# Phase-one input loading on the sync queue: order of the opening DMAs, earlier loading of the next batch's context, and a peeled last batch in the sync engine's loop

A Trainium2 kernel in raw Bass, reviewed for correctness before it was run.

## The reference

~~~python
import numpy as np
import jax
import jax.numpy as jnp
def _softmax(x, axis=-1):
    return jax.nn.softmax(x, axis=axis)
def _gelu(x):
    return jax.nn.gelu(x, approximate=True)
def _silu(x):
    return jax.nn.silu(x)
def _sigmoid(x):
    return jax.nn.sigmoid(x)
def _layernorm(x, axis=-1, eps=1e-05):
    m = jnp.mean(x, axis=axis, keepdims=True)
    v = jnp.var(x, axis=axis, keepdims=True)
    return (x - m) / jnp.sqrt(v + eps)
def _scatter_add(tgt, idx, src, axis=0):
    return tgt.at[idx].add(src)
def _segment_sum(src, seg, n):
    return jax.ops.segment_sum(src, seg, n)
kernel_name = 'mk_flamingo_gated_d1_seqx_r2_793fd1'
def setup_inputs(seed: int=0):
    np.random.seed(seed)
    _w = jnp.asarray
    def _rec_inputs():
        import jax
        import jax.numpy as jnp
        _rk = jax.random.key(seed)
        x = 4.136e-05 + 0.9999 * jax.random.normal(jax.random.fold_in(_rk, 1), (4, 1024, 1024), jnp.float32)
        _lenS = 1024 - jax.random.randint(jax.random.fold_in(_rk, 7), (4,), 0, max(1, 1024 // 4) + 1, jnp.int32)
        _lenS2 = 1024 - jax.random.randint(jax.random.fold_in(_rk, 8), (4,), 0, max(1, 1024 // 4) + 1, jnp.int32)
        _ctx_1024P = jax.random.normal(jax.random.fold_in(_rk, 11), (4, 16, 512), jnp.float32)
        _ctx_1024c = jax.random.dirichlet(jax.random.fold_in(_rk, 511), 0.3 * jnp.ones((16,), jnp.float32), (4, 1024))
        _ctx_1024t = jnp.einsum('bsk,bkd->bsd', _ctx_1024c, _ctx_1024P)
        _ctx_1024t = _ctx_1024t * jax.lax.rsqrt(jnp.mean(jnp.square(_ctx_1024t)) + 1e-12) * 0.953939
        ctx_1024 = -0.000292821 + 1.00034 * (_ctx_1024t + 0.3 * jax.random.normal(jax.random.fold_in(_rk, 611), (4, 1024, 512), jnp.float32))
        _g = jax.random.normal(jax.random.fold_in(_rk, 9001), (2, 1), jnp.float32)
        _g = jnp.sign(_g) * jnp.maximum(jnp.abs(_g), 1.0) + (_g == 0) * 1.0
        g_xattn = _g[0]
        g_ffn = _g[1]
        return (x, ctx_1024, g_xattn, g_ffn)
    x, ctx_1024, g_xattn, g_ffn = _rec_inputs()
    def _L0_xattn_setup():
        import jax, jax.numpy as jnp
        import numpy as np
        import math
        B, L, DM = (2, 1024, 512)
        DS, DC, EXP = (16, 4, 2)
        DI = EXP * DM
        DR = math.ceil(DM / 16)
        DT_MIN, DT_MAX, DT_FLOOR = (0.001, 0.1, 0.0001)
        def _ssm_forward(hidden_states, z, in_proj_w, conv_w, conv_b, x_proj_w, dt_proj_w, dt_proj_b, A_log, D):
            b = hidden_states.shape[0]
            x = jnp.einsum('ed,bld->bel', in_proj_w, hidden_states)
            xp = jnp.pad(x, ((0, 0), (0, 0), (DC - 1, 0)))
            xc = jax.lax.conv_general_dilated(xp, conv_w[:, None, :], window_strides=(1,), padding='VALID', dimension_numbers=('NCH', 'OIH', 'NCH'), feature_group_count=DI)
            u = jax.nn.silu(xc + conv_b[None, :, None])
            x_dbl = jnp.einsum('ke,bel->bkl', x_proj_w, u)
            dt_lo = x_dbl[:, :DR]
            Bm = x_dbl[:, DR:DR + DS]
            Cm = x_dbl[:, DR + DS:]
            delta = jax.nn.softplus(jnp.einsum('er,brl->bel', dt_proj_w, dt_lo) + dt_proj_b[None, :, None])
            A = -jnp.exp(A_log)
            def step(state, xs):
                d_t, B_t, C_t, u_t = xs
                dA = jnp.exp(d_t[..., None] * A)
                state = state * dA + (d_t * u_t)[..., None] * B_t[:, None, :]
                y_t = jnp.einsum('ben,bn->be', state, C_t)
                return (state, y_t)
            xs = (jnp.moveaxis(delta, -1, 0), jnp.moveaxis(Bm, -1, 0), jnp.moveaxis(Cm, -1, 0), jnp.moveaxis(u, -1, 0))
            state0 = jnp.zeros((b, DI, DS), delta.dtype)
            _, ys = jax.lax.scan(step, state0, xs)
            y = jnp.moveaxis(ys, 0, -1)
            y = y + D[None, :, None] * u
            y = y * jax.nn.silu(z)
            return jnp.swapaxes(y, 1, 2)
        key = jax.random.key(seed)
        ks = jax.random.split(key, 8)
        hidden_states = jax.random.normal(ks[0], (B, L, DM), jnp.float32)
        z = jax.random.normal(ks[1], (B, DI, L), jnp.float32)
        in_proj_w = jax.random.normal(ks[2], (DI, DM), jnp.float32) * DM ** (-0.5)
        conv_w = jax.random.normal(ks[3], (DI, DC), jnp.float32) * DC ** (-0.5)
        conv_b = jnp.zeros((DI,), jnp.float32)
        x_proj_w = jax.random.normal(ks[4], (DR + 2 * DS, DI), jnp.float32) * DI ** (-0.5)
        dt_std = DR ** (-0.5)
        dt_proj_w = jax.random.uniform(ks[5], (DI, DR), jnp.float32, -dt_std, dt_std)
        dt = jnp.exp(jax.random.uniform(ks[6], (DI,), jnp.float32) * (math.log(DT_MAX) - math.log(DT_MIN)) + math.log(DT_MIN))
        dt = jnp.clip(dt, DT_FLOOR)
        dt_proj_b = dt + jnp.log(-jnp.expm1(-dt))
        A_log = jnp.log(jnp.broadcast_to(jnp.arange(1, DS + 1, dtype=jnp.float32), (DI, DS)))
        D = jnp.ones((DI,), jnp.float32)
        return dict(hidden_states=hidden_states, z=z, in_proj_w=in_proj_w, conv_w=conv_w, conv_b=conv_b, x_proj_w=x_proj_w, dt_proj_w=dt_proj_w, dt_proj_b=dt_proj_b, A_log=A_log, D=D)
    _L0_xattn_all = _L0_xattn_setup()
    _L0_xattn_in = {k: v for k, v in _L0_xattn_all.items() if k in ('in_proj_w', 'conv_w', 'conv_b', 'x_proj_w', 'dt_proj_w', 'dt_proj_b', 'A_log', 'D')}
    del _L0_xattn_all
    def _L0_ffn_setup():
        import jax, jax.numpy as jnp
        import numpy as np
        E = 32
        K = 4
        G = 4
        TG = 2
        H = 1024
        F = 512
        FS = 1024
        SCALE = 2.0
        B, S = (2, 512)
        N = B * S
        CAP = 2 * (N * K // E)
        def _gate(x, gate_w, gate_bias):
            logits = x @ gate_w.T
            scores = jax.nn.sigmoid(logits)
            sc = scores + gate_bias
            n = x.shape[0]
            grp = sc.reshape(n, G, E // G)
            group_scores = jax.lax.top_k(grp, 2)[0].sum(-1)
            _, gidx = jax.lax.top_k(group_scores, TG)
            gmask = jnp.zeros((n, G), sc.dtype).at[jnp.arange(n)[:, None], gidx].set(1.0)
            smask = jnp.repeat(gmask, E // G, axis=1)
            tmp = jnp.where(smask > 0, sc, 0.0)
            _, topk_idx = jax.lax.top_k(tmp, K)
            topk_w = jnp.take_along_axis(scores, topk_idx, axis=1)
            topk_w = topk_w / (topk_w.sum(-1, keepdims=True) + 1e-20)
            return (topk_idx, topk_w * SCALE)
        def _moe(x, topk_idx, topk_w, w1, w2, w3):
            n = x.shape[0]
            flat_e = topk_idx.reshape(-1)
            oh = jax.nn.one_hot(flat_e, E, dtype=jnp.int32)
            pos = (jnp.cumsum(oh, axis=0) * oh).sum(-1) - 1
            keep = pos < CAP
            slot = jnp.where(keep, pos, CAP)
            x_rep = jnp.repeat(x, K, axis=0)
            buf = jnp.zeros((E, CAP, H), x.dtype).at[flat_e, slot].set(x_rep, mode='drop')
            h = jax.nn.silu(jnp.einsum('ech,ehf->ecf', buf, w1)) * jnp.einsum('ech,ehf->ecf', buf, w3)
            ob = jnp.einsum('ecf,efh->ech', h, w2)
            y = ob[flat_e, jnp.minimum(slot, CAP - 1)]
            y = jnp.where(keep[:, None], y, 0.0)
            return (y.reshape(n, K, H) * topk_w[:, :, None]).sum(1)
        key = jax.random.key(seed)
        ks = jax.random.split(key, 9)
        w = 0.02
        return {'hidden_states': jax.random.normal(ks[0], (B, S, H), jnp.float32), 'gate_w': jax.random.normal(ks[1], (E, H), jnp.float32) * w, 'gate_bias': jax.random.normal(ks[2], (E,), jnp.float32) * w, 'w1': jax.random.normal(ks[3], (E, H, F), jnp.float32) * w, 'w2': jax.random.normal(ks[4], (E, F, H), jnp.float32) * w, 'w3': jax.random.normal(ks[5], (E, H, F), jnp.float32) * w, 'shared_gate': jax.random.normal(ks[6], (H, FS), jnp.float32) * w, 'shared_up': jax.random.normal(ks[7], (H, FS), jnp.float32) * w, 'shared_down': jax.random.normal(ks[8], (FS, H), jnp.float32) * w}
    _L0_ffn_all = _L0_ffn_setup()
    _L0_ffn_in = {k: v for k, v in _L0_ffn_all.items() if k in ('gate_w', 'gate_bias', 'w1', 'w2', 'w3', 'shared_gate', 'shared_up', 'shared_down')}
    del _L0_ffn_all
    return {'x': x, 'ctx_1024': ctx_1024, 'g_xattn': g_xattn, 'g_ffn': g_ffn, 'L0_xattn_in_proj_w': _L0_xattn_in['in_proj_w'], 'L0_xattn_conv_w': _L0_xattn_in['conv_w'], 'L0_xattn_conv_b': _L0_xattn_in['conv_b'], 'L0_xattn_x_proj_w': _L0_xattn_in['x_proj_w'], 'L0_xattn_dt_proj_w': _L0_xattn_in['dt_proj_w'], 'L0_xattn_dt_proj_b': _L0_xattn_in['dt_proj_b'], 'L0_xattn_A_log': _L0_xattn_in['A_log'], 'L0_xattn_D': _L0_xattn_in['D'], 'L0_ffn_gate_w': _L0_ffn_in['gate_w'], 'L0_ffn_gate_bias': _L0_ffn_in['gate_bias'], 'L0_ffn_w1': _L0_ffn_in['w1'], 'L0_ffn_w2': _L0_ffn_in['w2'], 'L0_ffn_w3': _L0_ffn_in['w3'], 'L0_ffn_shared_gate': _L0_ffn_in['shared_gate'], 'L0_ffn_shared_up': _L0_ffn_in['shared_up'], 'L0_ffn_shared_down': _L0_ffn_in['shared_down']}
def reference(x, ctx_1024, g_xattn, g_ffn, L0_xattn_in_proj_w, L0_xattn_conv_w, L0_xattn_conv_b, L0_xattn_x_proj_w, L0_xattn_dt_proj_w, L0_xattn_dt_proj_b, L0_xattn_A_log, L0_xattn_D, L0_ffn_gate_w, L0_ffn_gate_bias, L0_ffn_w1, L0_ffn_w2, L0_ffn_w3, L0_ffn_shared_gate, L0_ffn_shared_up, L0_ffn_shared_down):
    import jax
    import jax.numpy as jnp
    def _L0_xattn_ref(hidden_states, z, in_proj_w, conv_w, conv_b, x_proj_w, dt_proj_w, dt_proj_b, A_log, D):
        import jax, jax.numpy as jnp
        import numpy as np
        import math
        B, L, DM = (2, 1024, 512)
        DS, DC, EXP = (16, 4, 2)
        DI = EXP * DM
        DR = math.ceil(DM / 16)
        DT_MIN, DT_MAX, DT_FLOOR = (0.001, 0.1, 0.0001)
        def _ssm_forward(hidden_states, z, in_proj_w, conv_w, conv_b, x_proj_w, dt_proj_w, dt_proj_b, A_log, D):
            b = hidden_states.shape[0]
            x = jnp.einsum('ed,bld->bel', in_proj_w, hidden_states)
            xp = jnp.pad(x, ((0, 0), (0, 0), (DC - 1, 0)))
            xc = jax.lax.conv_general_dilated(xp, conv_w[:, None, :], window_strides=(1,), padding='VALID', dimension_numbers=('NCH', 'OIH', 'NCH'), feature_group_count=DI)
            u = jax.nn.silu(xc + conv_b[None, :, None])
            x_dbl = jnp.einsum('ke,bel->bkl', x_proj_w, u)
            dt_lo = x_dbl[:, :DR]
            Bm = x_dbl[:, DR:DR + DS]
            Cm = x_dbl[:, DR + DS:]
            delta = jax.nn.softplus(jnp.einsum('er,brl->bel', dt_proj_w, dt_lo) + dt_proj_b[None, :, None])
            A = -jnp.exp(A_log)
            def step(state, xs):
                d_t, B_t, C_t, u_t = xs
                dA = jnp.exp(d_t[..., None] * A)
                state = state * dA + (d_t * u_t)[..., None] * B_t[:, None, :]
                y_t = jnp.einsum('ben,bn->be', state, C_t)
                return (state, y_t)
            xs = (jnp.moveaxis(delta, -1, 0), jnp.moveaxis(Bm, -1, 0), jnp.moveaxis(Cm, -1, 0), jnp.moveaxis(u, -1, 0))
            state0 = jnp.zeros((b, DI, DS), delta.dtype)
            _, ys = jax.lax.scan(step, state0, xs)
            y = jnp.moveaxis(ys, 0, -1)
            y = y + D[None, :, None] * u
            y = y * jax.nn.silu(z)
            return jnp.swapaxes(y, 1, 2)
        return _ssm_forward(hidden_states, z, in_proj_w, conv_w, conv_b, x_proj_w, dt_proj_w, dt_proj_b, A_log, D)
    def _L0_ffn_ref(hidden_states, gate_w, gate_bias, w1, w2, w3, shared_gate, shared_up, shared_down):
        import jax, jax.numpy as jnp
        import numpy as np
        E = 32
        K = 4
        G = 4
        TG = 2
        H = 1024
        F = 512
        FS = 1024
        SCALE = 2.0
        B, S = (2, 512)
        N = B * S
        CAP = 2 * (N * K // E)
        def _gate(x, gate_w, gate_bias):
            logits = x @ gate_w.T
            scores = jax.nn.sigmoid(logits)
            sc = scores + gate_bias
            n = x.shape[0]
            grp = sc.reshape(n, G, E // G)
            group_scores = jax.lax.top_k(grp, 2)[0].sum(-1)
            _, gidx = jax.lax.top_k(group_scores, TG)
            gmask = jnp.zeros((n, G), sc.dtype).at[jnp.arange(n)[:, None], gidx].set(1.0)
            smask = jnp.repeat(gmask, E // G, axis=1)
            tmp = jnp.where(smask > 0, sc, 0.0)
            _, topk_idx = jax.lax.top_k(tmp, K)
            topk_w = jnp.take_along_axis(scores, topk_idx, axis=1)
            topk_w = topk_w / (topk_w.sum(-1, keepdims=True) + 1e-20)
            return (topk_idx, topk_w * SCALE)
        def _moe(x, topk_idx, topk_w, w1, w2, w3):
            n = x.shape[0]
            flat_e = topk_idx.reshape(-1)
            oh = jax.nn.one_hot(flat_e, E, dtype=jnp.int32)
            pos = (jnp.cumsum(oh, axis=0) * oh).sum(-1) - 1
            keep = pos < CAP
            slot = jnp.where(keep, pos, CAP)
            x_rep = jnp.repeat(x, K, axis=0)
            buf = jnp.zeros((E, CAP, H), x.dtype).at[flat_e, slot].set(x_rep, mode='drop')
            h = jax.nn.silu(jnp.einsum('ech,ehf->ecf', buf, w1)) * jnp.einsum('ech,ehf->ecf', buf, w3)
            ob = jnp.einsum('ecf,efh->ech', h, w2)
            y = ob[flat_e, jnp.minimum(slot, CAP - 1)]
            y = jnp.where(keep[:, None], y, 0.0)
            return (y.reshape(n, K, H) * topk_w[:, :, None]).sum(1)
        b, s, h = hidden_states.shape
        x = hidden_states.reshape(-1, h)
        topk_idx, topk_w = _gate(x, gate_w, gate_bias)
        out = _moe(x, topk_idx, topk_w, w1, w2, w3)
        shared = jax.nn.silu(x @ shared_gate) * (x @ shared_up) @ shared_down
        return (out + shared).reshape(b, s, h)
    x = x + jnp.tanh(g_xattn[0]) * _L0_xattn_ref(ctx_1024, _layernorm(x, axis=-1), L0_xattn_in_proj_w, L0_xattn_conv_w, L0_xattn_conv_b, L0_xattn_x_proj_w, L0_xattn_dt_proj_w, L0_xattn_dt_proj_b, L0_xattn_A_log, L0_xattn_D)
    x = x + jnp.tanh(g_ffn[0]) * _L0_ffn_ref(_layernorm(x, axis=-1), L0_ffn_gate_w, L0_ffn_gate_bias, L0_ffn_w1, L0_ffn_w2, L0_ffn_w3, L0_ffn_shared_gate, L0_ffn_shared_up, L0_ffn_shared_down)
    return x
_drawn_inputs = setup_inputs
def setup_inputs(seed=0):
    import zlib
    import numpy as np
    out = dict(_drawn_inputs(seed))
    spreads = {'L0_xattn_conv_b': (0.0, 0.1), 'L0_xattn_D': (1.0, 0.2)}
    factors = {'L0_xattn_dt_proj_w': 4.68}
    for name, (base, spread) in spreads.items():
        noise = np.random.default_rng([zlib.crc32(name.encode()), seed]).standard_normal(out[name].shape)
        drawn = base * np.exp(spread * noise) if base else spread * noise
        out[name] = jnp.asarray(drawn.astype(out[name].dtype))
    for name, factor in factors.items():
        out[name] = (out[name] * factor).astype(out[name].dtype)
    return out
~~~

## The kernel before

This version passed the check below.

Parts that the change does not touch are left out, as marked.

~~~python
from contextlib import ExitStack
import concourse.bass as bass
from concourse import mybir
P = 128
B, L, DM = 4, 1024, 512
DI, NST, DR, DC = 1024, 16, 32, 4
H, F, FS = 1024, 512, 1024
NE, TOPK, NG, TG = 32, 4, 4, 2
CAP = 2 * (2 * 512 * TOPK // NE)
NT = B * L
SCALE, EPS = 2.0, 1e-5
ET = DI // P
KD = DM // P
KH = H // P
TT = NT // P
ST = NE * CAP // P
TPE = CAP // P
HB = 512
NEWTON = 3
ROOT = 3 + 3 * NEWTON
CHOICE = 21
ROUTE = CHOICE + 5
DROPPED = 1 << 16
ALU = mybir.AluOpType
ACT = mybir.ActivationFunctionType
F32 = mybir.dt.float32
F32R = mybir.dt.float32r
I32 = mybir.dt.int32
U32 = mybir.dt.uint32
AX = mybir.AxisListType.X
def after(eng, sem, value):
    if isinstance(value, int):
        if value > 0:
            eng.wait_ge(sem, value)
    else:
        assert value.min_val > 0
        eng.wait_ge(sem, value)
def turns(eng, n, body, last=False, first=1):
    for i in range(first):
        body(i)
    with eng.Fori(first, n - last) as i:
        body(i)
    if last:
        body(n - 1)
class Semaphores(list):
    def __init__(self, nc, ctx):
        self.nc = nc
        ctx.callback(self.give_back)
    def give_back(self):
        self.nc.clear_and_free_semaphores(self)
        self.nc.all_engine_barrier()
    def __call__(self, name):
        self.append(self.nc.alloc_semaphore(name))
        return self[-1]
class Steps:
    def __init__(self, eng, sem, per):
        self.eng, self.sem, self.per, self.n, self.turn = eng, sem, per, 0, 0
    def start(self, turn):
        self.turn, self.n = turn, 0
    def resume(self, turn, n):
        self.turn, self.n = turn, n
    def end(self):
        assert self.n == self.per, (self.n, self.per)
    def then(self, ins, gate=None):
        ins.then_inc(self.sem, 1)
        self.n += 1
        self.eng.wait_ge(self.sem, self.turn * self.per + self.n)
        if gate is not None:
            self.eng.sem_inc(gate, 1)
def inverse_root(st, dve, y, var, tmp):
    st.then(dve.tensor_scalar(tmp[:, 0:1], var, EPS, None, ALU.add))
    st.then(dve.tensor_scalar(tmp[:, 1:2].bitcast(I32), tmp[:, 0:1].bitcast(I32), 1, None, ALU.arith_shift_right))
    st.then(dve.tensor_scalar(y.bitcast(I32), tmp[:, 1:2].bitcast(I32), -1.0, float(0x5F3759DF), ALU.mult, ALU.add))
    for _ in range(NEWTON):
        st.then(dve.scalar_tensor_tensor(out=tmp[:, 1:2], in0=y, scalar=y, in1=tmp[:, 0:1], op0=ALU.mult, op1=ALU.mult))
        st.then(dve.tensor_scalar(tmp[:, 1:2], tmp[:, 1:2], -0.5, 1.5, ALU.mult, ALU.add))
        st.then(dve.tensor_tensor(y, y, tmp[:, 1:2], ALU.mult))
def mamba_inputs(nc, io, dr):
    with ExitStack() as ctx:
        sb = lambda name, shape, dt=F32: ctx.enter_context(nc.sbuf_tensor(name, shape, dt))
        sem = Semaphores(nc, ctx)
        DT, LOG, SR = ET + 2, ET + 4, 4
        w_in = sb("w_in", [P, KD, DI])
        w_x = sb("w_x", [P, ET, DR + 2 * NST])
        w_dt = sb("w_dt", [DR, DI])
        conv_w = sb("conv_w", [P, ET, DC])
        conv_b = sb("conv_b", [P, ET])
        dt_b = sb("dt_b", [P, ET])
        a_neg = sb("a_neg", [P, ET, NST + 1])
        ctxT = sb("ctxT", [P, 2 * KD * L])
        xpad = sb("xpad", [P, 2, L + DC])
        conv = sb("conv", [P, 2, L])
        u = sb("u", [P, 2 * ET * L])
        xd = sb("xd", [DR + 2 * NST, L])
        ebuf = sb("ebuf", [P, SR, L])
        rbuf = sb("rbuf", [P, SR, L])
        lbuf = sb("lbuf", [P, SR, L])
        cbuf = sb("cbuf", [P, 2, L])
        xz = sb("xz", [P, 2, L])
        stats = sb("stats", [P, 12])
        mv = sb("mv", [P, 2])
        rstd = sb("rstd", [P, 2, 2])
        root = sb("root", [P, 2])
        psX = [ctx.enter_context(nc.psum_tensor(f"psX{i}", [P, L], F32)) for i in range(2)]
        psT = ctx.enter_context(nc.psum_tensor("psT", [P, L], F32))
        psD = ctx.enter_context(nc.psum_tensor("psD", [DR + 2 * NST, L], F32))
        s_w = sem("p1_weights")
        s_first = sem("p1_first_operands")
        s_w2 = sem("p1_in_proj_rest")
        s_ctx = sem("p1_ctx_loaded")
        s_pad0 = sem("p1_padding_zero")
        s_psx = sem("p1_psum_full")
        s_pad = sem("p1_xpad_full")
        s_conv = sem("p1_conv_done")
        s_u = sem("p1_u_ready")
        s_xp = sem("p1_xproj_done")
        s_xd = sem("p1_xd_ready")
        s_xdst = sem("p1_xd_stored")
        s_dt = sem("p1_step_sizes")
        s_abs = sem("p1_abs_done")
        s_exp = sem("p1_exp_done")
        s_ln = sem("p1_ln_done")
        s_cor = sem("p1_correction")
        s_lc = sem("p1_log1p")
        s_dl = sem("p1_delta")
        s_du = sem("p1_du")
        s_st = [sem(f"p1_delta_stored{i}") for i in range(SR)]
        s_ust = [sem(f"p1_u_stored{i}") for i in range(ET)]
        s_xz = [sem(f"p1_xz_loaded{i}") for i in range(2)]
        s_z = sem("p1_z_stats")
        s_sz = sem("p1_gate")
        s_szst = [sem(f"p1_gate_stored{i}") for i in range(2)]
        s_ch = sem("p1_dve_steps")
        s_gate = sem("p1_dve_gate")
        s_a = sem("p1_a")
        s_a2 = sem("p1_a2")
        s_ast = sem("p1_a_stored")
        s_cst = sem("p1_correction_steps")
        block = ctx.enter_context(nc.Block())
        def behind(b, et, lag):
            b, et = b + (et - lag) // ET, (et - lag) % ET
            if isinstance(b, int) and not 0 <= b < B:
                return None
            return b, et, b * ET + et
        def steps(eng, body):
            def batch(b):
                for et in range(ET):
                    body(b, et)
            batch(0)
            batch(1)
            with eng.Fori(2, B) as b:
                batch(b)
            batch(B)
            batch(B + 1)
        def on_tile(b, et, lag, do):
            tile = behind(b, et, lag)
            if tile is not None:
                do(*tile)
        def u_at(b, et, start=0, size=L):
            return u[:, bass.ds(((b % 2) * ET + et) * L + start, size)]
        def tail(q):
            return isinstance(q, int) and q >= B * ET - LOG
        def times_u(eng, b, et, q):
            eng.wait_ge(s_dl, q + 1)
            after(eng, s_du, q)
            eng.tensor_tensor(ebuf[:, et % SR, :], rbuf[:, et % SR, :], u_at(b, et), ALU.mult).then_inc(s_du, 1)
        @block.sync
        def _(sp):
            w_src = io["w_in"].rearrange("(k p) e -> p k e", p=P)
            ctx_src = io["ctxT"].rearrange("b (k p) l -> b p k l", p=P)
            ctx_at = lambda b: ctxT[:, bass.ds((b % 2) * KD * L, KD * L)].rearrange("p (k l) -> p k l", k=KD)
            sp.dma_start(w_in[:, :, 0:HB], w_src[:, :, 0:HB]).then_inc(s_first, 16)
            sp.dma_start(ctx_at(0)[:, :, 0:HB], ctx_src[0][:, :, 0:HB]).then_inc(s_first, 16)
            sp.dma_start(ctx_at(0)[:, :, HB:L], ctx_src[0][:, :, HB:L]).then_inc(s_ctx, 16)
            def load_ctx(b):
                after(sp, s_psx, (b - 1) * ET)
                sp.dma_start(ctx_at(b), ctx_src[b]).then_inc(s_ctx, 16)
            for dst, src in ((w_x[:], io["w_x"].rearrange("(t p) k -> p t k", p=P)), (w_dt[:], io["w_dt"]),
                             (conv_w[:], io["conv_w"].rearrange("(t p) k -> p t k", p=P)),
                             (conv_b[:], io["conv_b"]), (dt_b[:], io["dt_b"]),
                             (a_neg[:], io["a_log_d"].rearrange("(t p) k -> p t k", p=P))):
                sp.dma_start(dst, src).then_inc(s_w, 16)
            sp.dma_start(w_in[:, :, HB:DI], w_src[:, :, HB:DI]).then_inc(s_w2, 16)
            def load_x(b, et, q):
                after(sp, s_szst[et % 2], (b * (ET // 2) + et // 2) * 16)
                sp.dma_start(xz[:, et % 2, :], io["x"][b, et * P:(et + 1) * P, :]).then_inc(s_xz[et % 2], 16)
            def store_gate(b, et, q):
                sp.wait_ge(s_sz, q + 1)
                sp.dma_start(dr["sz"][q], xz[:, et % 2, :]).then_inc(s_szst[et % 2], 16)
            def store_u(b, et, q):
                sp.wait_ge(s_u, q + 1)
                sp.dma_start(dr["u"][q], u_at(b, et)).then_inc(s_ust[et], 16)
            def store_bc(b):
                sp.wait_ge(s_xd, b + 1)
                for c in range(2):
                    sp.dma_start(dr["bc"][b, :, c, :], xd[DR + c * NST:DR + (c + 1) * NST, :]).then_inc(s_xdst, 16)
            def store_steps(b, et, q):
                sp.wait_ge(s_dl, q + 1)
                sp.dma_start(dr["dl"][q], rbuf[:, et % SR, :]).then_inc(s_st[et % SR], 16)
                sp.wait_ge(s_du, q + 1)
                sp.dma_start(dr["du"][q], ebuf[:, et % SR, :]).then_inc(s_st[et % SR], 16)
            def step(b, et):
                if et == 0 and not (isinstance(b, int) and not 0 < b < B):
                    load_ctx(b)
                on_tile(b, et, 0, load_x)
                on_tile(b, et, 1, store_gate)
                on_tile(b, et, 2, store_u)
                if et == 4 and not (isinstance(b, int) and not 0 < b <= B):
                    store_bc(b - 1)
                on_tile(b, et, LOG + 2, store_steps)
            steps(sp, step)
            sp.wait_ge(s_a2, 1)
            sp.dma_start(dr["a"].rearrange("t p n -> p t n"), a_neg[:]).then_inc(s_ast, 16)
            sp.wait_ge(s_ast, 16)
            sp.wait_ge(s_xdst, 32 * B)
            for s in s_ust:
                sp.wait_ge(s, 16 * B)
            for s in s_st:
                sp.wait_ge(s, 32 * B * ET // SR)
            for s in s_szst:
                sp.wait_ge(s, 16 * B * ET // 2)
        @block.tensor
        def _(pe):
            pe.wait_ge(s_first, 32)
            def in_proj(b, et, q):
                start = isinstance(b, int) and b == 0
                if et == 0 and not start:
                    pe.wait_ge(s_ctx, b * 16 + 16)
                if start and et == HB // P:
                    pe.wait_ge(s_w2, 16)
                after(pe, s_pad, q - 1)
                for hb in range(2):
                    if start and et == 0 and hb == 1:
                        pe.wait_ge(s_ctx, 16)
                    for k in range(KD):
                        mm = pe.matmul(psX[et % 2][:, hb * HB:(hb + 1) * HB], w_in[:, k, et * P:(et + 1) * P],
                                       ctxT[:, bass.ds((b % 2) * KD * L + k * L + hb * HB, HB)],
                                       start=(k == 0), stop=(k == KD - 1))
                mm.then_inc(s_psx, 1)
            def dt_proj(b, et, q):
                if et == 0:
                    pe.wait_ge(s_xd, b + 1)
                after(pe, s_abs, q)
                for hb in range(2):
                    mm = pe.matmul(psT[:, hb * HB:(hb + 1) * HB], w_dt[:, et * P:(et + 1) * P],
                                   xd[0:DR, hb * HB:(hb + 1) * HB], start=True, stop=True)
                mm.then_inc(s_dt, 1)
            def x_proj(b, et, q):
                pe.wait_ge(s_u, q + 1)
                if et == 0:
                    after(pe, s_xd, b)
                for hb in range(2):
                    mm = pe.matmul(psD[:, hb * HB:(hb + 1) * HB], w_x[:, et, :], u_at(b, et, hb * HB, HB),
                                   start=(et == 0), stop=(et == ET - 1))
                mm.then_inc(s_xp, 1)
            def step(b, et):
                on_tile(b, et, 0, in_proj)
                if isinstance(b, int) and b == 0 and et == 1:
                    pe.wait_ge(s_w, 16 * 6)
                on_tile(b, et, DT, dt_proj)
                on_tile(b, et, 2, x_proj)
            steps(pe, step)
        @block.scalar
        def _(act):
            act.wait_ge(s_w, 16 * 6)
            act.activation(a_neg[:, :, 0:NST], a_neg[:, :, 0:NST], ACT.Exp).then_inc(s_a, 1)
            act.wait_ge(s_pad0, 1)
            def low_rank(b):
                act.wait_ge(s_xp, b * ET + ET)
                after(act, s_xdst, b * 32)
                act.activation(xd[:, :], psD[:, :], ACT.Copy).then_inc(s_xd, 1)
            def u_silu(b, et, q):
                act.wait_ge(s_conv, q + 1)
                after(act, s_ust[et], b * 16)
                after(act, s_du, q - 2 * ET + 2)
                act.activation(u_at(b, et), conv[:, et % 2, :], ACT.Silu).then_inc(s_u, 1)
            def z_silu(b, et, q):
                act.wait_ge(s_z, q + 1)
                act.activation(xz[:, et % 2, :], xz[:, et % 2, :], ACT.Silu, bias=rstd[:, et % 2, 1:2],
                               scale=rstd[:, et % 2, 0:1]).then_inc(s_sz, 1)
            def pad(b, et, q):
                act.wait_ge(s_psx, q + 1)
                after(act, s_conv, q - 1)
                act.activation(xpad[:, et % 2, DC - 1:DC - 1 + L], psX[et % 2][:, :], ACT.Copy).then_inc(s_pad, 1)
            def softplus(b, et, q):
                act.wait_ge(s_dt, q + 1)
                after(act, s_st[et % SR], (b * (ET // SR) + et // SR) * 32)
                act.activation(rbuf[:, et % SR, :], psT[:, :], ACT.Relu, bias=dt_b[:, et:et + 1])
                act.activation(ebuf[:, et % SR, :], psT[:, :], ACT.Abs, bias=dt_b[:, et:et + 1]).then_inc(s_abs, 1)
                if et % 2:
                    act.wait_ge(s_abs, q + 1)
                    for e in (et - 1, et):
                        act.activation(ebuf[:, e % SR, :], ebuf[:, e % SR, :], ACT.Exp, scale=-1.0).then_inc(s_exp, 1)
                    act.wait_ge(s_exp, q + 1)
                    after(act, s_dl, q - SR + 1)
                    for e in (et - 1, et):
                        act.activation(lbuf[:, e % SR, :], ebuf[:, e % SR, :], ACT.Ln, bias=1.0).then_inc(s_ln, 1)
            def step(b, et):
                if et == 2 and not (isinstance(b, int) and not 0 < b <= B):
                    low_rank(b - 1)
                on_tile(b, et, 0, pad)
                on_tile(b, et, 1, u_silu)
                on_tile(b, et, 0, z_silu)
                on_tile(b, et, DT, softplus)
            steps(act, step)
        @block.vector
        def _(dve):
            dve.memset(xpad[:, :, 0:DC - 1], 0.0).then_inc(s_pad0, 1)
            st = Steps(dve, s_ch, 5 + ROOT)
            cs = Steps(dve, s_cst, 1)
            def gate_stats(b, et, q):
                st.start(q)
                dve.wait_ge(s_xz[et % 2], (b * (ET // 2) + et // 2) * 16 + 16)
                dve.bn_stats(stats[:, 0:6], xz[:, et % 2, 0:HB])
                st.then(dve.bn_stats(stats[:, 6:12], xz[:, et % 2, HB:L]), s_gate)
                st.then(dve.bn_aggr(mv[:, :], stats[:, :]))
                after(dve, s_sz, q - 1)
                inverse_root(st, dve, rstd[:, et % 2, 0:1], mv[:, 1:2], root)
                dve.scalar_tensor_tensor(out=rstd[:, et % 2, 1:2], in0=mv[:, 0:1], scalar=-1.0,
                                         in1=rstd[:, et % 2, 0:1], op0=ALU.mult, op1=ALU.mult).then_inc(s_z, 1)
            def convolve(b, et, q):
                dve.wait_ge(s_pad, q + 1)
                after(dve, s_u, q - 1)
                c = conv[:, et % 2, :]
                st.then(dve.tensor_scalar(c, xpad[:, et % 2, 0:L], conv_w[:, et, 0:1], conv_b[:, et:et + 1],
                                          ALU.mult, ALU.add))
                for k in range(1, DC - 1):
                    st.then(dve.scalar_tensor_tensor(out=c, in0=xpad[:, et % 2, k:k + L], scalar=conv_w[:, et, k:k + 1],
                                                     in1=c, op0=ALU.mult, op1=ALU.add))
                dve.scalar_tensor_tensor(out=c, in0=xpad[:, et % 2, DC - 1:DC - 1 + L],
                                         scalar=conv_w[:, et, DC - 1:DC], in1=c, op0=ALU.mult,
                                         op1=ALU.add).then_inc(s_conv, 1)
                st.end()
            def correction(b, et, q):
                cs.start(q)
                dve.wait_ge(s_exp, q + 1)
                after(dve, s_lc, q - 1)
                c = cbuf[:, et % 2, :]
                cs.then(dve.tensor_scalar(c, ebuf[:, et % SR, :], 1.0, 1.0, ALU.add, ALU.subtract))
                dve.tensor_tensor(c, ebuf[:, et % SR, :], c, ALU.subtract).then_inc(s_cor, 1)
            def step(b, et):
                on_tile(b, et, 0, gate_stats)
                if isinstance(b, int) and b == 0 and et == 0:
                    dve.wait_ge(s_a, 1)
                    dve.tensor_scalar(a_neg[:, :, 0:NST], a_neg[:, :, 0:NST], -1.0, None, ALU.mult).then_inc(s_a2, 1)
                on_tile(b, et, LOG, correction)
                on_tile(b, et, LOG + 1, lambda b, et, q: times_u(dve, b, et, q) if tail(q) else None)
                on_tile(b, et, 0, convolve)
            steps(dve, step)
        @block.gpsimd
        def _(pool):
            def delta(b, et, q):
                pool.wait_ge(s_ln, q + 1)
                pool.wait_ge(s_cor, q + 1)
                e = et % SR
                pool.tensor_tensor(lbuf[:, e, :], lbuf[:, e, :], cbuf[:, et % 2, :], ALU.add).then_inc(s_lc, 1)
                pool.wait_ge(s_lc, q + 1)
                pool.tensor_tensor(rbuf[:, e, :], rbuf[:, e, :], lbuf[:, e, :], ALU.add).then_inc(s_dl, 1)
                if not tail(q):
                    times_u(pool, b, et, q)
            steps(pool, lambda b, et: on_tile(b, et, LOG, delta))
def selective_scan(nc, io, dr):
    with ExitStack() as ctx:
        sb = lambda name, shape, dt=F32: ctx.enter_context(nc.sbuf_tensor(name, shape, dt))
        sem = Semaphores(nc, ctx)
        NU = B * ET
        HR, IR = 4, 4
        HALF = ET // 2
        GATED, SPREAD, COPIED, SKIPPED = 1, (3, 6), 10, 10
        ident = sb("ident2", [P, P])
        skip = sb("skip", [P, P])
        gate = sb("gate2", [P, 1])
        bc = sb("bc", [P, NST, 2, L])
        ad = sb("ad", [P, 2, NST + 1])
        dl = sb("dl", [P, 2, L])
        du = sb("du", [P, 2, L])
        ut = sb("ut", [P, L])
        sz = sb("szt", [P, L])
        xl = sb("xl", [P, ET, P])
        xo = sb("xo", [P, ET, P])
        dbu = sb("dbu", [P, IR, L])
        h = sb("h", [P, HR, L])
        hc = sb("hc", [P, 2, L])
        yt = sb("yt", [P, L])
        da = [ctx.enter_context(nc.psum_tensor(f"da{i}", [P, L], F32)) for i in range(2)]
        psy = ctx.enter_context(nc.psum_tensor("psy", [P, L], F32))
        pst = ctx.enter_context(nc.psum_tensor("pst", [P, ET, P], F32))
        s_c = sem("p2_constants")
        s_gate = sem("p2_gate")
        s_bc = [sem(f"p2_bc_loaded{n}") for n in range(NST)]
        s_ld = [sem(f"p2_unit_loaded{i}") for i in range(2)]
        s_ut = sem("p2_u_loaded")
        s_szl = sem("p2_silu_loaded")
        s_xl = sem("p2_x_loaded")
        s_xst = sem("p2_x1_stored")
        s_da = sem("p2_decay")
# ... lines 397 to 406 left out
        def _(sp):
# ... lines 408 to 417 left out
            for n in range(NST):
                load_bc(0, n)
                if n == NST // 2:
                    sp.dma_start(ut[:], dr["u"][0]).then_inc(s_ut, 16)
            def batch(b):
                for et in range(ET):
                    i = b * ET + et
                    known = isinstance(b, int)
                    first, final, last_batch = known and i == 0, known and i == NU - 1, known and b == B - 1
                    after(sp, s_scan, i * NST)
                    if not final:
                        load_steps(i + 1, (et + 1) % 2)
                    for n in range(NST):
# ... lines 431 to 433 left out
                        if n == SPREAD[1]:
                            after(sp, s_tr, 2 * i)
                            sp.dma_start(xl[:], io["x"][b].rearrange("(t p) (e c) -> e p t c", p=P, c=P)[et])\
                                .then_inc(s_xl, 16)
                        if n == COPIED and not first:
# ... lines 439 to 442 left out
                        if et == ET - 1 and not last_batch:
                            sp.wait_ge(s_hc, i * NST + n + 1)
                            load_bc(b + 1, n)
            turns(sp, B, batch, last=True)
            store(NU - 1, B - 1, ET - 1)
            sp.wait_ge(s_xst, 16 * NU)
        @block.scalar
        def _(act):
            act.dma_start(gate[:], io["g_x"].partition_broadcast(P)).then_inc(s_c, 16)
            act.dma_start(ident[:], io["ident"]).then_inc(s_c, 16)
            act.wait_ge(s_c, 32)
            act.activation(gate[:], gate[:], ACT.Tanh).then_inc(s_gate, 1)
# ... lines 455 to 458 left out
            def pair(j):
                for par in range(2):
                    i = j * 2 + par
                    first = isinstance(j, int) and i == 0
                    act.wait_ge(s_ld[par], j * 48 + 48)
                    for n in range(NST):
# ... lines 465 to 486 left out
        def _(dve):
# ... lines 488 to 497 left out
            def pair(j):
                for par in range(2):
                    i = j * 2 + par
                    first = isinstance(j, int) and i == 0
                    for n in range(NST):
                        dve.wait_ge(s_da, i * NST + n + 1)
# ... lines 504 to 518 left out
        def _(pe):
# ... lines 520 to 529 left out
            def pair(j):
                for par in range(2):
                    i = j * 2 + par
                    first = isinstance(j, int) and i == 0
                    for n in range(NST):
                        if n == 0:
# ... lines 536 to 552 left out
def shared_pass(nc, io, dr, part, slots, weights, out=None):
    route = part == 0
    with ExitStack() as ctx:
        nm = lambda name: f"{name}_s{part}"
        sb = lambda name, shape, dt=F32: ctx.enter_context(nc.sbuf_tensor(nm(name), shape, dt))
        ps = lambda name, shape: ctx.enter_context(nc.psum_tensor(nm(name), shape, F32))
        named = Semaphores(nc, ctx)
        sem = lambda name: named(nm(name))
        EG = NE // NG
        KF = HB // P
        WN = KH * HB
# ... lines 564 to 575 left out
        if route:
# ... lines 577 to 585 left out
            tok = sb("tok", [P, 2], I32)
            step = sb("token_step", [P, 1], I32)
            zero = sb("zero_table", [P, NE * CAP // P], I32)
            stats, mv, root, rstd = sb("stats", [P, 12]), sb("mv", [P, 2]), sb("root", [P, 2]), sb("rstd", [P, 1])
# ... lines 590 to 602 left out
        SUMS = TOPK + 1
        halves = (slice(0, WN // 2), slice(WN // 2, WN))
        NC = 8 if route else 2
# ... lines 606 to 635 left out
        def split(j, par):
            t = j * 2 + par
            i = isinstance(t, int)
            return t, i and t == 0, i and t < 2, i and t == TT - 1
        @block.sync
        def _(sp):
            consts = [(gate[:], io["g_f"].partition_broadcast(P)), (ident[:], io["ident"])]
            if route:
                consts += [(tri[:], io["tri"]), (iota[:], io["iota"].partition_broadcast(P)),
                           (lower[:].rearrange("p a b -> p (a b)"), io["lower"].partition_broadcast(P)),
                           (bias[:], io["gate_b"].partition_broadcast(P)), (tok[:], io["tok"]),
                           (gw[:], io["gate_w"].rearrange("(k p) e -> p k e", p=P))]
            for dst, src in consts:
                sp.dma_start(dst, src).then_inc(s_c, 16)
# ... lines 650 to 655 left out
            cols = slice(part * HB, (part + 1) * HB)
            for m, src in enumerate((io["w_sg"][:, cols], io["w_su"][:, cols], io["w_sd"][cols, :])):
                blocks = (KF if m == 2 else KH) // 2
                for half in range(2):
# ... lines 660 to 686 left out
        if route:
            @block.gpsimd
            def _(pool):
                pool.memset(ones[:], 1.0)
                pool.memset(run[:], 0.0)
                pool.memset(step[:], 2 * P)
                pool.memset(zero[:], 0).then_inc(s_init, 1)
                pool.wait_ge(s_tab, 16)
                pool.wait_ge(s_c, 16 * NC)
                def pair(j):
                    for par in range(2):
                        t, first, early, last = split(j, par)
                        if not (isinstance(j, int) and j == 0):
                            pool.wait_ge(s_sct[par], j * 16 * TOPK)
                            pool.tensor_tensor(tok[:, par:par + 1], tok[:, par:par + 1], step[:], ALU.add).then_inc(s_tok, 1)
                            pool.wait_ge(s_tok, t - 1)
                        pool.wait_ge(s_slot, t + 1)
# ... lines 704 to 711 left out
        else:
            @block.gpsimd
            def _(pool):
# ... lines 715 to 717 left out
                def pair(j):
                    for par in range(2):
                        t = j * 2 + par
                        after(pool, s_sum, (t - 2) * SUMS + TOPK if not isinstance(t, int) or t >= 2 else 0)
                        pool.tensor_copy(si[:, par, :], slots[:, bass.ds(t * TOPK, TOPK)]).then_inc(s_si, 1)
                        pool.wait_ge(s_si, t + 1)
# ... lines 724 to 851 left out
        def _(dve):
            f32 = lambda ap: ap.bitcast(F32)
            XH = 4 if route else 2
# ... lines 855 to 986 left out
def experts(nc, io, dr):
    with ExitStack() as ctx:
        sb = lambda name, shape, dt=F32: ctx.enter_context(nc.sbuf_tensor(name, shape, dt))
        ps = lambda name, shape: ctx.enter_context(nc.psum_tensor(name, shape, F32))
        sem = Semaphores(nc, ctx)
        KF = F // P
        WN = KH * F
        IR, WR, XT = 4, 4, 4
# ... lines 995 to 1027 left out
        ROUNDS = [("h", 0, 0), ("x", 0, 0), ("x", 0, 1), ("h", 1, 0), ("x", 1, 0), ("x", 1, 1)]
        NR = len(ROUNDS)
        HEAD = 2 * TPE
        def rounds(e):
            last = isinstance(e, int) and e == NE - 1
            kept = [r for r in ROUNDS if r[0] == "h" or not last]
            return [(kind, t, hb, HEAD + e * NR + n, n % 2) for n, (kind, t, hb) in enumerate(kept)]
        def four(body):
            def turn(j):
                for x in range(XT):
                    body(j * XT + x, j, x)
            return turn
        @block.sync
        def _(sp):
# ... lines 1042 to 1044 left out
            def load_matrix(e, j, x, m):
                c = (3 * x + m) % 2
                after(sp, s_wlo, 3 * e + m - 1)
                src = (io["w1"], io["w3"], io["w2"])[m][e]
                sp.dma_start(raw[:, c, :].rearrange("p (k f) -> p k f", k=KF if m == 2 else KH),
                             src.rearrange("(k p) f -> p k f", p=P)).then_inc(s_raw[c], 16)
            for r in range(TPE):
                load_ids(r, r)
            load_matrix(0, 0, 0, 0)
            sp.dma_start(ident[:], io["ident"]).then_inc(s_c, 16)
            for r in range(TPE, IR):
                load_ids(r, r)
            load_matrix(0, 0, 0, 1)
            def expert(e, j, x):
                first, last = isinstance(e, int) and e == 0, isinstance(e, int) and e == NE - 1
                load_matrix(e, j, x, 2)
                if not last:
                    nj, nx = (j, x + 1) if x + 1 < XT else (j + 1, 0)
                    load_matrix(e + 1, nj, nx, 0)
                for t in range(TPE):
                    if not first:
                        sp.wait_ge(s_oa, TPE * (e - 1) + t + 1)
                        sp.wait_ge(s_ob, TPE * (e - 1) + t + 1)
                        sp.dma_start(dr["ob"].rearrange("(s p) h -> s p h", p=P)[TPE * (e - 1) + t], ob[:, t, :])\
                            .then_inc(s_obst[t], 16)
                if not (isinstance(e, int) and e + 2 >= NE):
                    for t in range(TPE):
                        sp.wait_ge(s_gat[t], e * 16 + 16)
# ... lines 1073 to 1084 left out
        def _(pool):
            def expert(e, j, x):
                for t in range(TPE):
                    pool.wait_ge(s_ids[(TPE * x + t) % IR], (e // 2) * 16 + 16)
                    if isinstance(e, int) and e < 2:
                        pool.wait_ge(s_tr, 2 * t + 2) if e else None
                    else:
# ... lines 1092 to 1099 left out
        def _(pe):
# ... lines 1101 to 1121 left out
            def expert(e, j, x):
                for m, dst, done, read in ((0, psG, s_g, s_sg), (1, psU, s_u, s_h)):
                    pe.wait_ge(s_wlo, 3 * e + m + 1)
                    for t in range(TPE):
                        if m == 0:
                            pe.wait_ge(s_tlo, (HEAD + (e - 1) * NR + (3 if t == 0 else 6)) if not (isinstance(e, int) and e == 0)
                                       else 2 * t + 2)
                        after(pe, read, TPE * (e - 1) + t + 1 if not (isinstance(e, int) and e == 0) else 0)
                        product(dst[t][:], [[xT[:, t, part, k, :] for part in range(2)] for k in range(KH)],
                                [weights_of(x, m, k, 0) for k in range(KH)], done)
# ... lines 1132 to 1143 left out
            turns(pe, NE // XT, four(expert), last=True)
        def splits(eng, e, step):
            for kind, t, hb, n, bank in rounds(e):
                dst = hT[:, t, :, :, :] if kind == "h" else xT[:, t, :, 4 * hb:4 * hb + 4, :]
                step(kind, t, n, bank, dst, e)
        @block.scalar
        def _(act):
            def head(kind, t, n, bank, dst, e):
                act.wait_ge(s_tr, n + 1)
                if kind == "h":
                    after(act, s_d, 4 * (e - 1) + 2 * t + 2 if not (isinstance(e, int) and e == 0) else 0)
                elif e is not None:
                    act.wait_ge(s_u, TPE * e + TPE)
                act.activation(dst[:, 0], psT[bank][:], ACT.Copy).then_inc(s_thi, 1)
            def matrix_head(e, j, x, m):
                c, slot = (3 * x + m) % 2, (3 * x + m) % WR
                act.wait_ge(s_raw[c], ((3 * e + m) // 2) * 16 + 16)
                if m == 0:
                    after(act, s_d, 4 * (e - 1) if not (isinstance(e, int) and e < 2) else 0)
                else:
                    after(act, (s_g, s_u)[m - 1], TPE * e)
# ... lines 1165 to 1169 left out
            def silu(e, t):
                act.wait_ge(s_g, TPE * e + t + 1)
                if not (isinstance(e, int) and e == 0):
                    act.wait_ge(s_tr, HEAD + (e - 1) * NR + (1 if t == 0 else 4))
                act.activation(sg[:, t, :], psG[t][:], ACT.Silu).then_inc(s_sg, 1)
            def expert(e, j, x):
                last = isinstance(e, int) and e == NE - 1
                nj, nx = (j, x + 1) if x + 1 < XT else (j + 1, 0)
                matrix_head(e, j, x, 2)
# ... lines 1179 to 1193 left out
        def _(dve):
# ... lines 1195 to 1205 left out
            def expert(e, j, x):
                last = isinstance(e, int) and e == NE - 1
                nj, nx = (j, x + 1) if x + 1 < XT else (j + 1, 0)
                matrix_rest(e, j, x, 2)
# ... lines 1210 to 1225 left out
def program(nc, io, out):
    dt = lambda name, shape, t=F32: nc.dram_tensor(name, shape, t, kind="Internal").ap()
# ... lines 1228 to 1230 left out
    dr["tab"] = dt("scratch_tab", (NE * CAP, 1), I32)
    mamba_inputs(nc, io, dr)
    selective_scan(nc, io, dr)
    with (nc.sbuf_tensor("slots", [P, TT * TOPK], I32) as slots, nc.sbuf_tensor("weights", [P, TT * TOPK], F32) as weights):
        shared_pass(nc, io, dr, 0, slots, weights)
        experts(nc, io, dr)
        shared_pass(nc, io, dr, 1, slots, weights, out)
def kernel(x, ctx_1024, g_xattn, g_ffn, L0_xattn_in_proj_w, L0_xattn_conv_w, L0_xattn_conv_b, L0_xattn_x_proj_w,
           L0_xattn_dt_proj_w, L0_xattn_dt_proj_b, L0_xattn_A_log, L0_xattn_D, L0_ffn_gate_w, L0_ffn_gate_bias,
           L0_ffn_w1, L0_ffn_w2, L0_ffn_w3, L0_ffn_shared_gate, L0_ffn_shared_up, L0_ffn_shared_down):
    import numpy as np
    import concourse.bacc as bacc
    from concourse.bass_utils import run_bass_kernel_spmd
    per_tile = lambda v: np.ascontiguousarray(np.asarray(v).reshape(-1, P).T)
# ... lines 1245 to 1256 left out
    io = {k: nc.dram_tensor("in_" + k, a.shape, mybir.dt.from_np(a.dtype), kind="ExternalInput").ap()
          for k, a in arrays.items()}
    out = nc.dram_tensor("out", (B, L, H), F32, kind="ExternalOutput").ap()
    program(nc, io, out)
    r = run_bass_kernel_spmd(nc, [{"in_" + k: a for k, a in arrays.items()}], core_ids=[0])
    return r.results[0]["out"]
~~~

## The change

The change aims to shorten the start of the first phase and to hide the load of each batch's context behind the previous batch. The first tile of `x` and the small weights are queued ahead of the second half of context 0. Context `b + 1` is fetched at tile 1 of batch `b` instead of at the start of its own batch. `steps` gains an `ahead` argument, so the sync engine runs its last real batch outside the loop and skips the prefetch there.

~~~diff
--- before.py
+++ after.py
@@ -141,15 +141,17 @@
             b, et = b + (et - lag) // ET, (et - lag) % ET
             if isinstance(b, int) and not 0 <= b < B:
                 return None
             return b, et, b * ET + et
-        def steps(eng, body):
+        def steps(eng, body, ahead=0):
             def batch(b):
                 for et in range(ET):
                     body(b, et)
             batch(0)
             batch(1)
-            with eng.Fori(2, B) as b:
+            with eng.Fori(2, B - ahead) as b:
+                batch(b)
+            for b in range(B - ahead, B):
                 batch(b)
             batch(B)
             batch(B + 1)
         def on_tile(b, et, lag, do):
@@ -170,21 +172,22 @@
             ctx_src = io["ctxT"].rearrange("b (k p) l -> b p k l", p=P)
             ctx_at = lambda b: ctxT[:, bass.ds((b % 2) * KD * L, KD * L)].rearrange("p (k l) -> p k l", k=KD)
             sp.dma_start(w_in[:, :, 0:HB], w_src[:, :, 0:HB]).then_inc(s_first, 16)
             sp.dma_start(ctx_at(0)[:, :, 0:HB], ctx_src[0][:, :, 0:HB]).then_inc(s_first, 16)
-            sp.dma_start(ctx_at(0)[:, :, HB:L], ctx_src[0][:, :, HB:L]).then_inc(s_ctx, 16)
+            def load_x(b, et, q):
+                after(sp, s_szst[et % 2], (b * (ET // 2) + et // 2) * 16)
+                sp.dma_start(xz[:, et % 2, :], io["x"][b, et * P:(et + 1) * P, :]).then_inc(s_xz[et % 2], 16)
+            load_x(0, 0, 0)
             def load_ctx(b):
                 after(sp, s_psx, (b - 1) * ET)
                 sp.dma_start(ctx_at(b), ctx_src[b]).then_inc(s_ctx, 16)
             for dst, src in ((w_x[:], io["w_x"].rearrange("(t p) k -> p t k", p=P)), (w_dt[:], io["w_dt"]),
                              (conv_w[:], io["conv_w"].rearrange("(t p) k -> p t k", p=P)),
                              (conv_b[:], io["conv_b"]), (dt_b[:], io["dt_b"]),
                              (a_neg[:], io["a_log_d"].rearrange("(t p) k -> p t k", p=P))):
                 sp.dma_start(dst, src).then_inc(s_w, 16)
+            sp.dma_start(ctx_at(0)[:, :, HB:L], ctx_src[0][:, :, HB:L]).then_inc(s_ctx, 16)
             sp.dma_start(w_in[:, :, HB:DI], w_src[:, :, HB:DI]).then_inc(s_w2, 16)
-            def load_x(b, et, q):
-                after(sp, s_szst[et % 2], (b * (ET // 2) + et // 2) * 16)
-                sp.dma_start(xz[:, et % 2, :], io["x"][b, et * P:(et + 1) * P, :]).then_inc(s_xz[et % 2], 16)
             def store_gate(b, et, q):
                 sp.wait_ge(s_sz, q + 1)
                 sp.dma_start(dr["sz"][q], xz[:, et % 2, :]).then_inc(s_szst[et % 2], 16)
             def store_u(b, et, q):
@@ -199,17 +202,18 @@
                 sp.dma_start(dr["dl"][q], rbuf[:, et % SR, :]).then_inc(s_st[et % SR], 16)
                 sp.wait_ge(s_du, q + 1)
                 sp.dma_start(dr["du"][q], ebuf[:, et % SR, :]).then_inc(s_st[et % SR], 16)
             def step(b, et):
-                if et == 0 and not (isinstance(b, int) and not 0 < b < B):
-                    load_ctx(b)
-                on_tile(b, et, 0, load_x)
+                if not (isinstance(b, int) and b == 0 and et == 0):
+                    on_tile(b, et, 0, load_x)
+                if et == 1 and not (isinstance(b, int) and b + 1 >= B):
+                    load_ctx(b + 1)
                 on_tile(b, et, 1, store_gate)
                 on_tile(b, et, 2, store_u)
                 if et == 4 and not (isinstance(b, int) and not 0 < b <= B):
                     store_bc(b - 1)
                 on_tile(b, et, LOG + 2, store_steps)
-            steps(sp, step)
+            steps(sp, step, ahead=1)
             sp.wait_ge(s_a2, 1)
             sp.dma_start(dr["a"].rearrange("t p n -> p t n"), a_neg[:]).then_inc(s_ast, 16)
             sp.wait_ge(s_ast, 16)
             sp.wait_ge(s_xdst, 32 * B)
~~~

## The check

The check is the build for the chip, then a run in the instruction-level simulator with its race detector on. The run must end, and the outputs must be finite and agree with the reference within bounds. The ways it can end:

A. it passes
B. a data race: two accesses to the same memory (SBUF, PSUM or DRAM) that nothing orders, a PSUM bank conflict among them
C. a semaphore race: a wait that different increments can meet, or an increment or clear that is not ordered with a wait and can change what the wait sees
D. deadlock or hang: instructions wait on each other for ever, whether the build finds the cycle, the simulator stops, or the run times out
E. NaN or inf turns up in an output or on the way
F. wrong values: finite, but they differ from the reference by more than the check allows
G. a read of memory that was never written or still holds another tile's data, or an access out of bounds
H. the build refuses the kernel: no space, an operand or instruction that the hardware rules do not allow, or a check of the builder such as low-precision accumulation
I. the chip stops the program with an error

## The review, before the run

**Loop shape.** With `ahead=1` the sync engine runs batches 0 and 1, then `Fori(2, 3)`, then 3, 4 and 5. `load_ctx` is called with 1, 2, 3, and `b + 1 >= B` skips it from batch 3 on. Each context is loaded once. The other engines pass `ahead=0`, so `range(B, B)` is empty. In the loop the wait is `(b + 1 - 1) * ET`, at least 16. Safe.

**`xz`.** `load_x(0, 0, 0)` is issued early and skipped at (0, 0). Counts on `s_xz[0]` are unchanged, and each reload still waits for `s_szst`. Safe.

**`ctxT` reuse.** Context `b + 1` goes into half `(b + 1) % 2`, last read by batch `b - 1`. `after(sp, s_psx, (b - 1) * ET)` with the shifted argument waits for `b * ET` finished products, which covers that batch. No write-after-read problem.

**Deadlock.** At step 8b+1 the sync engine now waits for product 8b-1. PE reaches that product through pads, u tiles and step sizes that need sync stores from earlier steps only. The `softplus` of four steps before needs the `store_steps` of that same earlier step, already issued. No cycle.

**`s_w`, `s_first`, `s_w2`.** All are waited for at their full totals (96, 32, 16). Moving the `s_w` group earlier changes timing only. Buffer sizes, shapes and arithmetic are untouched.

**`s_ctx`, the least trusted place.** One semaphore counts every context DMA after the first half. PE waits for 16 at (0, 0), `hb == 1`, and for `b * 16 + 16` at the start of later batches. An intermediate value identifies a transfer only if the next transfer on `s_ctx` is issued after that wait has passed.

Before the change, position gave this order. `load_ctx(1)` stood at (1, 0), after `store_u` of tile 5 had waited for `s_u >= 6`. That count descends through `s_conv`, `s_pad` and `s_psx` from PE work behind its wait for 16. `load_ctx(2)` at (2, 0) was likewise behind PE's wait for 32.

After the change, trace the sync engine from the start:
- It issues `ctx_at(0)[:, :, HB:L]` on `s_ctx`, then the rest of `w_in`.
- Step (0, 0) does nothing.
- Step (0, 1) issues `load_x(0, 1)` with a wait value of 0, so there is no wait.
- It then issues `load_ctx(1)` with `after(sp, s_psx, 0)`, again no wait.

Both `s_ctx` transfers are therefore in flight while PE sits at `pe.wait_ge(s_ctx, 16)`. Ten increments from the half of context 0 and six from context 1 meet that wait, and PE could read columns of context 0 that have not landed. The Trainium skill's page "DMA: Bandwidth & Descriptors" describes this case: a DMA raises its semaphore in parts as up to 16 engines finish, completion is not FIFO per issuing engine, and two in-flight transfers should not share a semaphore.

The later loads have no wait on `s_ctx` before them either. `load_ctx(2)` at (1, 1) waits for `s_psx >= 8`, the end of batch 0. PE's wait for 32 stands in the ninth product, so it is not ordered before that issue. `load_ctx(3)` stands in the same place relative to the wait for 48.

The rest of the kernel avoids this pattern: `s_ust` has eight semaphores, `s_st` four, `s_xz` and `s_szst` two each, `s_bc` sixteen. That suggests the detector does not credit queue order between the increments of two DMAs on one semaphore. Without a report the values would probably be right. The remaining doubt is whether the detector treats one queue as ordered, or reports the unordered read of `ctxT` as a data race first.

Chances: A 0.11, B 0.07, C 0.77, D 0.02, E 0.005, F 0.01, G 0.005, H 0.01, I 0.00.

Forecast: C.

## The result

The version failed with a semaphore race.

~~~text
SemaphoreRace: PE (I-430) waits for semaphore $103 p1_ctx_loaded >= 16, which can be met by SP (I-61) (incremented it to 16) and also by SP (I-64) (incremented it to 32): on hardware the wait may pass after either.
~~~

## The repair

A later version passed the same check. Against the failing version:

~~~diff
--- before.py
+++ after.py
@@ -173,18 +173,19 @@
             ctx_at = lambda b: ctxT[:, bass.ds((b % 2) * KD * L, KD * L)].rearrange("p (k l) -> p k l", k=KD)
             sp.dma_start(w_in[:, :, 0:HB], w_src[:, :, 0:HB]).then_inc(s_first, 16)
             sp.dma_start(ctx_at(0)[:, :, 0:HB], ctx_src[0][:, :, 0:HB]).then_inc(s_first, 16)
             def load_x(b, et, q):
                 after(sp, s_szst[et % 2], (b * (ET // 2) + et // 2) * 16)
                 sp.dma_start(xz[:, et % 2, :], io["x"][b, et * P:(et + 1) * P, :]).then_inc(s_xz[et % 2], 16)
             load_x(0, 0, 0)
             def load_ctx(b):
                 after(sp, s_psx, (b - 1) * ET)
+                sp.wait_ge(s_ctx, b * 16)
                 sp.dma_start(ctx_at(b), ctx_src[b]).then_inc(s_ctx, 16)
             for dst, src in ((w_x[:], io["w_x"].rearrange("(t p) k -> p t k", p=P)), (w_dt[:], io["w_dt"]),
                              (conv_w[:], io["conv_w"].rearrange("(t p) k -> p t k", p=P)),
                              (conv_b[:], io["conv_b"]), (dt_b[:], io["dt_b"]),
                              (a_neg[:], io["a_log_d"].rearrange("(t p) k -> p t k", p=P))):
                 sp.dma_start(dst, src).then_inc(s_w, 16)
             sp.dma_start(ctx_at(0)[:, :, HB:L], ctx_src[0][:, :, HB:L]).then_inc(s_ctx, 16)
             sp.dma_start(w_in[:, :, HB:DI], w_src[:, :, HB:DI]).then_inc(s_w2, 16)
             def store_gate(b, et, q):
~~~

## Why

**The fault.** `s_ctx` counts every context DMA except the first half of context 0, which counts on `s_first`. In the failing version two transfers on `s_ctx` can be in flight while the tensor engine still waits for the first. These lines of the change bring that about:

- `if et == 1 and not (isinstance(b, int) and b + 1 >= B):`
- `load_ctx(b + 1)`

`load_ctx` itself was not changed. Its only guard is `after(sp, s_psx, (b - 1) * ET)`, which protects the half of `ctxT` about to be overwritten. For `b = 1` the value is 0, and `after` emits no wait for 0.

**Events on the sync engine.** After the small weights it issues these, in order:

1. `sp.dma_start(ctx_at(0)[:, :, HB:L], ...)`, which takes `s_ctx` to 16.
2. The rest of `w_in`, on `s_w2`.
3. At step (0, 1), `load_x`. Its wait value is also 0, so it is issued at once.
4. In the same step, `load_ctx(1)`, which takes `s_ctx` to 32.

The first and last of these four are three DMAs apart with no wait between them. That fits SP (I-61) and SP (I-64) in the message.

The tensor engine reaches `pe.wait_ge(s_ctx, 16)` in tile 0 of batch 0, before the `hb == 1` products. Nothing orders the completion of the two DMAs, so increments of either can lift the count to 16. This is the message: the wait "can be met by SP (I-61) (incremented it to 16) and also by SP (I-64) (incremented it to 32)".

**Why the earlier version was free of it.** `load_ctx(1)` stood at step (1, 0). Step (0, 7) had just run `store_u` for tile 5, which waits for `s_u >= 6`. That count comes through `s_conv`, `s_pad` and `s_psx` from products issued behind the tensor engine's wait for 16. The order was a by-product of position, and the move lost it.

**The repair.** One line is added to `load_ctx`: `sp.wait_ge(s_ctx, b * 16)`. Before context `b` is issued, every earlier transfer on `s_ctx` must have counted in full:

| DMA | sync engine waits for | total afterwards | PE waits for |
|---|---|---|---|
| second half of context 0 | – | 16 | 16 |
| context 1 | 16 | 32 | 32 |
| context 2 | 32 | 48 | 48 |
| context 3 | 48 | 64 | 64 |

At most one transfer on `s_ctx` is now in flight, so each threshold means that its own transfer has landed. The tensor engine may still look at the semaphore after it has gone past 16, and that is harmless because the first transfer is complete by then. This is a cure and not a silencing: the missing order between the two DMAs now exists. It cannot deadlock on itself, because the sync engine waits only for DMAs it has already issued.

The line also covers `load_ctx(2)` against the wait for 32. That load waits for `s_psx >= 8`, while the wait for 32 stands in the ninth product. The message names only the first pair, and no run shows this one reported.

**Not involved.** The early `load_x(0, 0, 0)`, the `ahead` argument, the new place of the small weights and that of the second half of context 0 all stay in the passing version.

**Not settled.** No run shows whether the values would have been wrong, or what the extra wait costs. One semaphore per half of `ctxT` is another possible repair (not run).

## On a chip

It could do harm: the tensor engine could multiply by columns 512 to 1023 of context 0 before all of them had landed, and give wrong values. This rests on the Trainium skill's page "DMA: Bandwidth & Descriptors", which reports stale data on trn2 when two DMAs in flight share one semaphore; this kernel was not run on a chip.

## The review in hindsight

The review forecast C and named the very wait and the two transfers in the message. The deciding step was the walk through the sync engine's first steps with real wait values: "It then issues `load_ctx(1)` with `after(sp, s_psx, 0)`, again no wait." Comparing this with the old position, where `s_u >= 6` gave the order, showed what the move had removed.

There is one real flaw. The review says that an intermediate value identifies a transfer "only if the next transfer on `s_ctx` is issued after that wait has passed". That is too strict. It is enough that the next transfer is issued after the earlier one has counted in full, whether or not the waiter has looked yet. The repair does just this on the sync engine, without hearing that the tensor engine's wait on `s_ctx` has passed, and it passed. The review's doubt whether queue order would be credited is closed by the run for this wait: both DMAs come from the sync engine, and the wait was still reported.

## What to carry to other kernels

When a load is moved earlier to prefetch, list every wait that used to stand between it and the previous DMA on the same semaphore, and evaluate the remaining guards for the first trips, where a value of 0 emits no wait. A guard that protects the buffer from being overwritten too early need not keep the semaphore's counts apart. If two DMAs on one semaphore can be in flight together, an intermediate threshold does not say which has landed, even when one engine issues both; in this kernel, waiting for the full count of all earlier transfers before issuing the next restored the meaning.
